# MLP stage: token transposes for the next lot moved ahead of the down projection, with job, bank and semaphore bookkeeping rebuilt around it

A Trainium2 kernel in raw Bass, reviewed for correctness before it was run.

## The reference

~~~python
import numpy as np
import jax
import jax.numpy as jnp
def _softmax(x, axis=-1):
    return jax.nn.softmax(x, axis=axis)
def _gelu(x):
    return jax.nn.gelu(x, approximate=True)
def _silu(x):
    return jax.nn.silu(x)
def _sigmoid(x):
    return jax.nn.sigmoid(x)
def _layernorm(x, axis=-1, eps=1e-05):
    m = jnp.mean(x, axis=axis, keepdims=True)
    v = jnp.var(x, axis=axis, keepdims=True)
    return (x - m) / jnp.sqrt(v + eps)
def _scatter_add(tgt, idx, src, axis=0):
    return tgt.at[idx].add(src)
def _segment_sum(src, seg, n):
    return jax.ops.segment_sum(src, seg, n)
kernel_name = 'mk_vit_tower_postln_d1_tok_img1024_r4_c0a3e3'
def setup_inputs(seed: int=0):
    np.random.seed(seed)
    _w = jnp.asarray
    def _rec_inputs():
        import jax
        import jax.numpy as jnp
        _rk = jax.random.key(seed)
        x = -0.000222058 + 0.999998 * jax.random.normal(jax.random.fold_in(_rk, 1), (16, 3, 256, 256), jnp.float32)
        return x
    x = _rec_inputs()
    def _L0_tok_setup():
        import jax, jax.numpy as jnp
        import numpy as np
        EPS = 1e-09
        def _dw_conv2d(x, kern, stride, pad):
            return jax.lax.conv_general_dilated(x, kern, window_strides=(stride, stride), padding=[(pad[0], pad[0]), (pad[1], pad[1])], dimension_numbers=('NCHW', 'OIHW', 'NCHW'), feature_group_count=x.shape[1])
        key = jax.random.key(seed)
        k1, k2 = jax.random.split(key)
        image = jax.random.normal(k1, (8, 3, 256, 256), dtype=jnp.float32)
        template = jax.random.normal(k2, (3, 31, 31), dtype=jnp.float32)
        return {'image': image, 'template': template, 'stride': 1}
    _L0_tok_all = _L0_tok_setup()
    _L0_tok_in = {k: v for k, v in _L0_tok_all.items() if k in ('template',)}
    del _L0_tok_all
    def _L0_attn_setup():
        import jax, jax.numpy as jnp
        import numpy as np
        B, N, D = (2, 512, 256)
        H, QH, DH = (8, 16, 64)
        SOFTCLAMP = 50.0
        def _rmsnorm(x, w):
            eps = jnp.finfo(x.dtype).eps
            return x * jax.lax.rsqrt(jnp.mean(x * x, axis=-1, keepdims=True) + eps) * w
        def _l2norm(x):
            n = jnp.maximum(jnp.linalg.norm(x, axis=-1, keepdims=True), 1e-12)
            return x / n
        def _mh_rmsnorm(x, gamma):
            scale = (gamma + 1.0) * np.sqrt(x.shape[-1]).astype(np.float32)
            return _l2norm(x) * scale[None, :, None, :]
        key = jax.random.key(seed)
        ks = jax.random.split(key, 7)
        return {'tokens': jax.random.normal(ks[0], (B, N, D), jnp.float32), 'norm_w': jnp.ones((D,), jnp.float32) + 0.02 * jax.random.normal(ks[1], (D,), jnp.float32), 'Wq': 0.02 * jax.random.normal(ks[2], (D, QH * DH), jnp.float32), 'Wkv': 0.02 * jax.random.normal(ks[3], (D, 2 * H * DH), jnp.float32), 'Wout': 0.02 * jax.random.normal(ks[4], (H * DH, D), jnp.float32), 'q_gamma': 0.02 * jax.random.normal(ks[5], (QH, DH), jnp.float32), 'k_gamma': 0.02 * jax.random.normal(ks[6], (H, DH), jnp.float32)}
    _L0_attn_all = _L0_attn_setup()
    _L0_attn_in = {k: v for k, v in _L0_attn_all.items() if k in ('norm_w', 'Wq', 'Wkv', 'Wout', 'q_gamma', 'k_gamma')}
    del _L0_attn_all
    def _L0_ffn_setup():
        import jax, jax.numpy as jnp
        import numpy as np
        D_IN, D_HID = (256, 1024)
        def _ternary(key, shape):
            return jax.random.randint(key, shape, -1, 2).astype(jnp.float32)
        def _tlin(x, w, s):
            return jnp.einsum('bsi,oi->bso', x, w) * s
        key = jax.random.key(seed)
        ks = jax.random.split(key, 12)
        inv = lambda fan: 1.0 / np.sqrt(fan).astype(np.float32)
        return {'x': jax.random.normal(ks[0], (4, 512, D_IN), dtype=jnp.float32), 'w1_w': _ternary(ks[1], (D_HID, D_IN)), 'w1_s': jax.random.uniform(ks[2], (D_HID,), dtype=jnp.float32) * inv(D_IN), 'w2_w': _ternary(ks[3], (D_HID, D_IN)), 'w2_s': jax.random.uniform(ks[4], (D_HID,), dtype=jnp.float32) * inv(D_IN), 'h1_w': _ternary(ks[5], (D_HID, D_HID)), 'h1_s': jax.random.uniform(ks[6], (D_HID,), dtype=jnp.float32) * inv(D_HID), 'h2_w': _ternary(ks[7], (D_HID, D_HID)), 'h2_s': jax.random.uniform(ks[8], (D_HID,), dtype=jnp.float32) * inv(D_HID), 'w3_w': _ternary(ks[9], (D_IN, D_HID)), 'w3_s': jax.random.uniform(ks[10], (D_IN,), dtype=jnp.float32) * inv(D_HID)}
    _L0_ffn_all = _L0_ffn_setup()
    _L0_ffn_in = {k: v for k, v in _L0_ffn_all.items() if k in ('w1_w', 'w1_s', 'w2_w', 'w2_s', 'h1_w', 'h1_s', 'h2_w', 'h2_s', 'w3_w', 'w3_s')}
    del _L0_ffn_all
    return {'x': x, 'L0_tok_template': _L0_tok_in['template'], 'L0_attn_norm_w': _L0_attn_in['norm_w'], 'L0_attn_Wq': _L0_attn_in['Wq'], 'L0_attn_Wkv': _L0_attn_in['Wkv'], 'L0_attn_Wout': _L0_attn_in['Wout'], 'L0_attn_q_gamma': _L0_attn_in['q_gamma'], 'L0_attn_k_gamma': _L0_attn_in['k_gamma'], 'L0_ffn_w1_w': _L0_ffn_in['w1_w'], 'L0_ffn_w1_s': _L0_ffn_in['w1_s'], 'L0_ffn_w2_w': _L0_ffn_in['w2_w'], 'L0_ffn_w2_s': _L0_ffn_in['w2_s'], 'L0_ffn_h1_w': _L0_ffn_in['h1_w'], 'L0_ffn_h1_s': _L0_ffn_in['h1_s'], 'L0_ffn_h2_w': _L0_ffn_in['h2_w'], 'L0_ffn_h2_s': _L0_ffn_in['h2_s'], 'L0_ffn_w3_w': _L0_ffn_in['w3_w'], 'L0_ffn_w3_s': _L0_ffn_in['w3_s']}
def reference(x, L0_tok_template, L0_attn_norm_w, L0_attn_Wq, L0_attn_Wkv, L0_attn_Wout, L0_attn_q_gamma, L0_attn_k_gamma, L0_ffn_w1_w, L0_ffn_w1_s, L0_ffn_w2_w, L0_ffn_w2_s, L0_ffn_h1_w, L0_ffn_h1_s, L0_ffn_h2_w, L0_ffn_h2_s, L0_ffn_w3_w, L0_ffn_w3_s):
    import jax
    import jax.numpy as jnp
    def _L0_tok_ref(image, template, stride):
        import jax, jax.numpy as jnp
        import numpy as np
        EPS = 1e-09
        def _dw_conv2d(x, kern, stride, pad):
            return jax.lax.conv_general_dilated(x, kern, window_strides=(stride, stride), padding=[(pad[0], pad[0]), (pad[1], pad[1])], dimension_numbers=('NCHW', 'OIHW', 'NCHW'), feature_group_count=x.shape[1])
        C, th, tw = template.shape
        pad = (th // 2, tw // 2)
        patch_elements = float(th * tw)
        flat = template.reshape(C, -1)
        mu = flat.mean(axis=-1, keepdims=True)
        sd = flat.std(axis=-1, keepdims=True)
        norm_t = ((flat - mu) / (sd + EPS)).reshape(C, th, tw) / patch_elements
        t_kern = norm_t[:, None]
        result = _dw_conv2d(image, t_kern, stride, pad)
        mean_kern = jnp.full((C, 1, th, tw), 1.0 / patch_elements, dtype=image.dtype)
        m1 = _dw_conv2d(image, mean_kern, stride, pad)
        m2 = _dw_conv2d(image * image, mean_kern, stride, pad)
        std = jnp.sqrt(m2 - m1 * m1)
        result = result / (std + EPS)
        result = result.mean(axis=1)
        result = jnp.where(jnp.isnan(result), jnp.zeros((), result.dtype), result)
        return result
    def _L0_attn_ref(tokens, norm_w, Wq, Wkv, Wout, q_gamma, k_gamma):
        import jax, jax.numpy as jnp
        import numpy as np
        B, N, D = (2, 512, 256)
        H, QH, DH = (8, 16, 64)
        SOFTCLAMP = 50.0
        def _rmsnorm(x, w):
            eps = jnp.finfo(x.dtype).eps
            return x * jax.lax.rsqrt(jnp.mean(x * x, axis=-1, keepdims=True) + eps) * w
        def _l2norm(x):
            n = jnp.maximum(jnp.linalg.norm(x, axis=-1, keepdims=True), 1e-12)
            return x / n
        def _mh_rmsnorm(x, gamma):
            scale = (gamma + 1.0) * np.sqrt(x.shape[-1]).astype(np.float32)
            return _l2norm(x) * scale[None, :, None, :]
        b, n, d = tokens.shape
        x = _rmsnorm(tokens, norm_w)
        q = (x @ Wq).reshape(b, n, QH, DH).transpose(0, 2, 1, 3)
        kv = x @ Wkv
        k = kv[..., :H * DH].reshape(b, n, H, DH).transpose(0, 2, 1, 3)
        v = kv[..., H * DH:].reshape(b, n, H, DH).transpose(0, 2, 1, 3)
        q = _mh_rmsnorm(q, q_gamma)
        k = _mh_rmsnorm(k, k_gamma)
        g = QH // H
        q = q.reshape(b, H, g, n, DH)
        sim = jnp.einsum('bhgid,bhjd->bhgij', q, k)
        sim = jnp.tanh(sim / SOFTCLAMP) * SOFTCLAMP
        sim = sim * DH ** (-0.5)
        neg = -jnp.finfo(sim.dtype).max
        causal = jnp.triu(jnp.ones((n, n), dtype=bool), 1)
        sim = jnp.where(causal, neg, sim)
        attn = jax.nn.softmax(sim, axis=-1)
        out = jnp.einsum('bhgij,bhjd->bhid', attn, v)
        out = out.transpose(0, 2, 1, 3).reshape(b, n, H * DH)
        return out @ Wout
    def _L0_ffn_ref(x, w1_w, w1_s, w2_w, w2_s, h1_w, h1_s, h2_w, h2_s, w3_w, w3_s):
        import jax, jax.numpy as jnp
        import numpy as np
        D_IN, D_HID = (256, 1024)
        def _ternary(key, shape):
            return jax.random.randint(key, shape, -1, 2).astype(jnp.float32)
        def _tlin(x, w, s):
            return jnp.einsum('bsi,oi->bso', x, w) * s
        h = jax.nn.silu(_tlin(x, w1_w, w1_s)) * _tlin(x, w2_w, w2_s)
        h = jax.nn.gelu(_tlin(h, h1_w, h1_s), approximate=False)
        h = jax.nn.gelu(_tlin(h, h2_w, h2_s), approximate=False)
        return _tlin(h, w3_w, w3_s)
    h = _L0_tok_ref(x, L0_tok_template, 1)
    h = _layernorm(h + _L0_attn_ref(h, L0_attn_norm_w, L0_attn_Wq, L0_attn_Wkv, L0_attn_Wout, L0_attn_q_gamma, L0_attn_k_gamma), axis=-1)
    h = _layernorm(h + _L0_ffn_ref(h, L0_ffn_w1_w, L0_ffn_w1_s, L0_ffn_w2_w, L0_ffn_w2_s, L0_ffn_h1_w, L0_ffn_h1_s, L0_ffn_h2_w, L0_ffn_h2_s, L0_ffn_w3_w, L0_ffn_w3_s), axis=-1)
    return h
_drawn_inputs = setup_inputs
def setup_inputs(seed=0):
    import zlib
    import numpy as np
    out = dict(_drawn_inputs(seed))
    spreads = {}
    factors = {'L0_attn_q_gamma': 3.909,
     'L0_attn_k_gamma': 3.965,
     'L0_ffn_w1_w': 8.0,
     'L0_ffn_w1_s': 8.0,
     'L0_ffn_w2_w': 8.0,
     'L0_ffn_w2_s': 8.0,
     'L0_ffn_h1_w': 8.0,
     'L0_ffn_h1_s': 8.0,
     'L0_ffn_h2_w': 8.0,
     'L0_ffn_h2_s': 8.0,
     'L0_ffn_w3_w': 8.0,
     'L0_ffn_w3_s': 8.0}
    for name, (base, spread) in spreads.items():
        noise = np.random.default_rng([zlib.crc32(name.encode()), seed]).standard_normal(out[name].shape)
        drawn = base * np.exp(spread * noise) if base else spread * noise
        out[name] = jnp.asarray(drawn.astype(out[name].dtype))
    for name, factor in factors.items():
        out[name] = (out[name] * factor).astype(out[name].dtype)
    return out
~~~

## The kernel before

This version passed the check below.

Parts that the change does not touch are left out, as marked.

~~~python
from contextlib import ExitStack
import concourse.bass as bass
from concourse import mybir
F32 = mybir.dt.float32
F32R = mybir.dt.float32r
F16 = mybir.dt.float16
I32 = mybir.dt.int32
ALU = mybir.AluOpType
ACT = mybir.ActivationFunctionType
AX_X = mybir.AxisListType.X
P = 128
IMGS, CHANNELS, SIDE = 16, 3, 256
TH = 31
HALF = TH // 2
TAPS = TH * TH
PR, PC = 8, 16
NR, NC = SIDE // PR, SIDE // PC
GI = P // NR
GROUPS = IMGS // GI
RI = 5
CJ = 3
XW = GI * (NR + 4) * NC
SEG = 2 * HALF + 1 + SIDE
SCAN = SIDE + HALF
SUMS = SCAN + 1
XT_W = GI * SEG + HALF
COLS = PR * SIDE
EPS_T = 1e-9
TROWS, TCOLS = TH + 16, TH + 32
def settle(eng, sem):
    eng.sem_inc(sem, 1)
def token_stage(nc, X, XT, TF, TPAD, H, WORDS, WEIGHTS):
    with ExitStack() as ctx:
        sb = lambda name, shape, dt=F32: ctx.enter_context(nc.sbuf_tensor(name, shape, dt))
        sem = lambda name: ctx.enter_context(nc.semaphore(name))
        psum = lambda name, shape: ctx.enter_context(nc.psum_tensor(name, shape, F32))
# ... lines 37 to 93 left out
        LAST = GROUPS * CHANNELS - 1
        def planes(eng, body, first):
            first()
            with eng.Fori(0, GROUPS - 1) as g:
                for c in range(CHANNELS):
                    body(g, c, g * CHANNELS + c, False)
            for c in range(CHANNELS):
                body(GROUPS - 1, c, LAST - CHANNELS + 1 + c, True)
        def after(g, c):
            return (g, c + 1) if c + 1 < CHANNELS else (g + 1, 0)
        @block.sync
        def _(sp):
            sp.dma_start(tmpl, TF).then_inc(s_tload, 16)
            sp.dma_start(xt[:], XT[0, 0].rearrange("p (b w) -> p b w", b=2)).then_inc(s_xt, 16)
            sp.dma_start(xp[:], X[0, 0]).then_inc(s_xp, 16)
            sp.wait_ge(s_tdve, 6)
# ... lines 110 to 119 left out
            def load_xt(g, c, n):
                sp.wait_ge(s_down, n * 4 + 1)
                sp.dma_start(xt[:], XT[g, c].rearrange("p (b w) -> p b w", b=2)).then_inc(s_xt, 16)
            def first():
                load_xt(0, 1, 1)
            def body(g, c, n, last):
                if c == 1:
                    rows = bass.ds(g * (P // GROUPS), P // GROUPS)
# ... lines 128 to 135 left out
            planes(sp, body, first)
            sp.wait_ge(s_store, 16 * GROUPS + 16)
            sp.wait_ge(s_copies, 16 * GROUPS)
        @block.gpsimd
        def _(pool):
            pool.sem_inc(s_lo, 1)
            pool.sem_inc(s_acc, 4)
            pool.sem_inc(s_result, 1)
            pool.memset(ident[:], 0.0).then_inc(s_const, 1)
            pool.memset(tpad, 0.0).then_inc(s_const, 1)
            pool.memset(across_in[:], 0.0).then_inc(s_const, 1)
# ... lines 147 to 149 left out
            def split_lo(c, n):
                pool.wait_ge(s_hi, n + 1)
                pool.tensor_tensor(x_lo[:, c].rearrange("p r g c -> p (r g c)"), xp[:],
                                   x_hi[:, c].rearrange("p r g c -> p (r g c)"),
                                   ALU.subtract).then_inc(s_lo, 1)
            def first():
                split_lo(0, 0)
                for c in range(CHANNELS):
                    pool.wait_ge(s_whi, c + 1)
                    pool.tensor_tensor(w_lo[:, c].rearrange("p i a w -> p (i a) w"), w_raw[c],
                                       w_hi[:, c].rearrange("p i a w -> p (i a) w"),
                                       ALU.subtract).then_inc(s_wlo, 1)
            def body(g, c, n, last):
                if not (last and c == 2):
                    split_lo((c + 1) % CHANNELS, n + 1)
# ... lines 165 to 184 left out
        def _(act):
# ... lines 186 to 188 left out
            def split_hi(c, n):
                act.wait_ge(s_xp, n * 16 + 16)
                act.wait_ge(s_conv, n * 4 + 4)
                act.activation(x_hi[:, c].rearrange("p r g c -> p (r g c)"), xp[:], ACT.Copy).then_inc(s_hi, 1)
            def square(n):
                act.wait_ge(s_xt, n * 16 + 16)
                act.wait_ge(s_down, n * 4 + 1)
                act.activation(xt_sq[:], xt[:], ACT.Square).then_inc(s_sq, 1)
            def regroup(n):
                for k in range(4):
# ... lines 199 to 206 left out
            def turned(n):
                for k in range(8):
# ... lines 209 to 213 left out
                    dst = dst.rearrange("p (a w) -> p a w", a=2)[:, :, TH:SEG]
                    act.activation(dst, turn[:, k % 4], ACT.Copy).then_inc(s_across, 1)
            def moments(n):
                act.wait_ge(s_box, n + 2)
# ... lines 218 to 223 left out
            def bands(c):
                act.wait_ge(s_wraw[c], 16 * PR)
                act.activation(w_hi[:, c].rearrange("p i a w -> p (i a) w"), w_raw[c], ACT.Copy).then_inc(s_whi, 1)
            def first():
                square(0)
# ... lines 229 to 237 left out
                regroup(1)
            def body(g, c, n, last):
                if last and c == 2:
                    return
# ... lines 242 to 249 left out
        def _(dve):
# ... lines 251 to 258 left out
            dve.wait_ge(s_tdve, 2)
            dve.tensor_scalar(tmpl, tmpl, tstat[:, 1:2], None, ALU.subtract).then_inc(s_tdve, 1)
            dve.wait_ge(s_tdve, 3)
            dve.tensor_tensor_reduce(tsq, tmpl, tmpl, 1.0, 0.0, ALU.mult, ALU.add,
# ... lines 263 to 292 left out
            def variance(n):
                dve.wait_ge(s_box, n + 2)
                dve.wait_ge(s_msq, n + 1)
                dve.scalar_tensor_tensor(out=var[:], in0=box[:, 1, :, HALF:SCAN], scalar=1.0 / TAPS,
                                         in1=var[:], op0=ALU.mult, op1=ALU.subtract).then_inc(s_var, 1)
                dve.wait_ge(s_var, 2 * n + 1)
                dve.wait_ge(s_point, n * 3 + 3)
# ... lines 300 to 323 left out
            def first():
# ... lines 325 to 330 left out
                dve.wait_ge(s_wlo, CHANNELS)
            def body(g, c, n, last):
                more = not (last and c == 2)
                scale(n, 0)
# ... lines 335 to 348 left out
        def _(pe):
# ... lines 350 to 379 left out
            def first():
                turn_sums(0, range(8))
            def body(g, c, n, last):
                correlate(c, n, 0)
                if not (last and c == 2):
# ... lines 385 to 391 left out
D, QH, HEADS, DH = SIDE, 16, 8, 64
TOK = SIDE
FB = D // P
EB = HEADS * DH // P
CLAMP = 50.0
HID = 1024
EPS_RMS = 1.1920928955078125e-07
EPS_LN = 1e-5
BANKS = 3
NH = GI * HEADS
SLOTS = (
# ... lines 403 to 411 left out
def first_order():
# ... lines 413 to 416 left out
    return order + [("make", 0, j) for j in (12, 13, 14, 15)]
def attention_order(last):
    order = []
    for n in range(NH + 2):
# ... lines 421 to 439 left out
RMS_AT = 2 * HEADS + 1
CHUNKS = 8
WORD_COLS = 2 * (D // P) * HID + 2 * (HID // P) * HID + (HID // P) * D
CW = WORD_COLS // (GROUPS * CHUNKS)
# ... lines 444 to 447 left out
class Stretch:
    def __init__(self, order, before, ahead):
        self.order, self.before, self.ahead = order, before, ahead
        self.jobs, self.counts = {}, []
# ... lines 452 to 458 left out
    def jobs_before(self, g):
        return g * len(BODY.jobs) + len(FIRST.jobs) if self.before else 0
    def emptied_before(self, g, on):
        return g * BODY.total[on] + FIRST.total[on] if self.before else 0
FIRST = Stretch(first_order(), False, 0)
BODY = Stretch(attention_order(False), True, 1)
FINAL = Stretch(attention_order(True), True, 1)
def every_part(eng, emit):
    emit(FIRST, 0)
    with eng.Fori(0, GROUPS - 1) as g:
        emit(BODY, g)
    emit(FINAL, GROUPS - 1)
def attention_stage(nc, H, WQKV, WO, NW, GQ, GK, WORDS, X1, fine):
    W3 = QH * DH + 2 * HEADS * DH
    KV = QH * DH
    QK = KV + HEADS * DH
    with ExitStack() as ctx:
        sb = lambda name, shape, dt=F32: ctx.enter_context(nc.sbuf_tensor(name, shape, dt))
        sem = lambda name: ctx.enter_context(nc.semaphore(name))
        psum = lambda name, shape: ctx.enter_context(nc.psum_tensor(name, shape, F32))
# ... lines 479 to 560 left out
        WH = W3 // 2
        staged = [buf[:, 0:W3].rearrange("p (f c) -> p f c", f=FB)
                  for buf in (probs[:].rearrange("p a b c -> p (a b c)"), raw[:].rearrange("p a b -> p (a b)"))]
        WPARTS = [(half, f) for half in range(2) for f in range(FB)]
        image = lambda g, img: g * GI + img
        @block.sync
        def _(sp):
# ... lines 568 to 575 left out
            def group(g, run):
                if run is BODY:
                    sp.wait_ge(s_job, run.jobs_before(g))
                    sp.dma_start(hn[:], rows(g + 1)).then_inc(s_hn, 16)
                for c in range(CHUNKS):
# ... lines 581 to 584 left out
                    sp.dma_start(words[:], WORDS[:, bass.ds((g * CHUNKS + c) * CW, CW)].bitcast(I32))\
                      .then_inc(s_words, 16)
                sp.wait_ge(s_x1, g + 1)
                for half in range(2):
                    sp.dma_start(X1[g * 2 + half], h[:, 4 * half:4 * half + 4].rearrange("p a c -> p (a c)"))\
# ... lines 590 to 592 left out
            group(GROUPS - 1, FINAL)
            sp.wait_ge(s_store, 32 * GROUPS + 32)
        @block.gpsimd
        def _(pool):
            pool.memset(ident[:], 0.0).then_inc(s_const, 1)
            pool.memset(mask[:], 1.0).then_inc(s_const, 1)
            pool.memset(neg_half[:], -0.5).then_inc(s_const, 1)
# ... lines 600 to 606 left out
            def emit(run, g):
                for step in run.order:
# ... lines 609 to 616 left out
                    elif kind == "weights":
                        for k, (half, f) in enumerate(WPARTS):
                            pool.wait_ge(s_whi, k + 1)
                            cols = slice(half * WH, half * WH + WH)
                            pool.tensor_tensor(w_lo[:, f, cols], staged[half][:, f], w_hi[:, f, cols].bitcast(F32),
                                               ALU.subtract).then_inc(s_wlo, 1)
                    elif kind == "root":
                        tb = step[2]
# ... lines 625 to 646 left out
        def _(act):
# ... lines 648 to 650 left out
            def read_out(run, g, step):
                act.wait_ge(s_job, run.jobs_before(g) + run.jobs[step] + 1)
                return job[:, run.jobs[step] % BANKS]
            def emit(run, g):
                for step in run.order:
# ... lines 656 to 670 left out
                    elif kind == "turn_h":
# ... lines 672 to 674 left out
                        act.activation(dst, bank.rearrange("p (a r i) -> p a r i", a=4, i=GI),
                                       ACT.Copy).then_inc(s_hthi, 1)
                    elif kind == "make":
                        img, j = step[1], step[2]
                        tb, r = j // 4, j % 4
                        m = image(g, img)
                        if j < 8:
# ... lines 682 to 692 left out
                            if r == 2:
                                t = 2 * m + tb
                                count = run.counts[run.jobs[step]][1]
                                act.wait_ge(s_emptied["act"], run.emptied_before(g, "act") + count)
                                act.wait_ge(s_ss, t + 1)
                                act.activation(squares[:, 0:QK], raw[:, tb], ACT.Square).then_inc(s_sq, 1)
                        elif r < 2:
                            bank = read_out(run, g, step)
# ... lines 701 to 713 left out
                    elif kind == "turn_o":
# ... lines 715 to 718 left out
                        act.activation(dst, bank.rearrange("p (e r a) -> p e r a", e=EB, a=PR),
                                       ACT.Copy).then_inc(s_emptied["act"], 1)
            every_part(act, emit)
        @block.vector
        def _(dve):
# ... lines 724 to 726 left out
            def read_out(run, g, step):
                dve.wait_ge(s_job, run.jobs_before(g) + run.jobs[step] + 1)
                return job[:, run.jobs[step] % BANKS]
            def emit(run, g):
                for step in run.order:
# ... lines 732 to 795 left out
                    elif kind == "project":
# ... lines 797 to 800 left out
                        dve.tensor_tensor(h[:, 2 * k:2 * k + 2], bank, h[:, 2 * k:2 * k + 2], ALU.add)\
                           .then_inc(s_emptied["dve"], 1)
                        dve.wait_ge(s_emptied["dve"], run.emptied_before(g, "dve") + run.counts[run.jobs[step]][1])
                        for a in range(2 * k, 2 * k + 2):
                            ins = dve.bn_stats(stats[:, a], h[:, a])
                        if k == 3:
                            ins.then_inc(s_stats, 1)
                if run.before:
# ... lines 809 to 814 left out
                    for a in range(PR):
                        ins = dve.tensor_scalar(h[:, a], h[:, a], moments[:, a, 0:1], rstd[:, a:a + 1],
                                                ALU.subtract, ALU.mult)
                    ins.then_inc(s_x1, 1)
            every_part(dve, emit)
            chunks = GROUPS * CHUNKS
# ... lines 821 to 828 left out
        def _(pe):
            pe.sem_inc(s_score, 16)
            pe.sem_inc(s_mix, 16)
            pe.wait_ge(s_const, 6)
            def free_bank(run, g, step):
                k = run.jobs[step]
                if k >= BANKS:
                    on, count = run.counts[k - BANKS]
                    pe.wait_ge(s_emptied[on], run.emptied_before(g, on) + count)
                elif k == 0 and run.before:
                    for on in s_emptied:
                        pe.wait_ge(s_emptied[on], run.emptied_before(g, on))
                return job[:, k % BANKS]
            def emit(run, g):
                for step in run.order:
                    kind = step[0]
                    if kind == "turn_h":
# ... lines 846 to 849 left out
                        for a in range(4):
                            ins = pe.transpose(bank[:, a * P:(a + 1) * P], hn[:, 4 * half + a, f * P:(f + 1) * P], ident[:])
                        ins.then_inc(s_job, 1)
                    elif kind == "make":
                        img, j = step[1], step[2]
                        tb, r = j // 4, j % 4
                        bank = free_bank(run, g, step)
                        if j < 8:
                            if j == 0 and ("turn_h", 3) in run.jobs and img in (0, GI):
                                pe.wait_ge(s_emptied["dve"], run.emptied_before(g, "dve") + run.counts[run.jobs["turn_h", 3]][1])
                            if run is FIRST and j in (0, 2):
                                pe.wait_ge(s_wlo, 2 if j == 0 else len(WPARTS))
                            terms = [(f, x, w) for f in range(FB) for x, w in ((ht_hi, w_hi), (ht_hi, w_lo), (ht_lo, w_hi))]
                            for t, (f, x, w) in enumerate(terms):
                                ins = pe.matmul(bank, x[:, f, img % GI, P * tb:P * tb + P], w[:, f, 512 * r:512 * r + 512],
                                                start=(t == 0), stop=(t == len(terms) - 1))
                            ins.then_inc(s_job, 1)
                        else:
                            tb -= 2
                            pe.wait_ge(s_qn, image(g, img) * 2 + tb + 1)
                            for e in range(4):
# ... lines 871 to 875 left out
                                ins = pe.transpose(bank[:, e * P:(e + 1) * P], src, ident[:])
                            ins.then_inc(s_job, 1)
                    elif kind == "score":
                        n = step[1]
# ... lines 880 to 904 left out
                    elif kind == "turn_o":
# ... lines 906 to 909 left out
                        for e in range(EB):
                            ins = pe.transpose(bank[:, e * P:(e + 1) * P], rows[:, e * P:(e + 1) * P], ident[:])
                        ins.then_inc(s_job, 1)
                    elif kind == "project":
                        k = step[1]
                        bank = free_bank(run, g, step)
                        if k == 0:
                            pe.wait_ge(s_emptied["act"], run.emptied_before(g, "act") + run.total["act"])
                            if run is not FIRST:
                                pe.wait_ge(s_wout, 16)
                        for a in range(2):
                            for e in range(EB):
                                ins = pe.matmul(bank[:, a * D:(a + 1) * D],
                                                ot[:, e, 2 * k + a].rearrange("p r i -> p (r i)"), w_out[:, e],
                                                start=(e == 0), stop=(e == EB - 1), skip_group_check=True)
                        ins.then_inc(s_job, 1)
            every_part(pe, emit)
KD, KH = D // P, HID // P
HT = 4 * P
SA = HT // P
RING = 8
UNITS = 3 * KH
def mlp_jobs():
    order = [("turn", f) for f in range(KD)]
    order += [(w, m) for m in range(KH) for w in ("gate", "up")]
    order += [("mid1", m) for m in range(KH)] + [("mid2", m) for m in range(KH)]
    order += [("down", s) for s in range(SA // 2)]
    reader = {"turn": "dve", "gate": "act", "up": "up", "mid1": "gelu", "mid2": "gelu", "down": "dve"}
    reads, jobs, after = {"act": 0, "dve": 0, "gelu": 0, "up": 0}, {}, []
    for step in order:
        reads[reader[step[0]]] += 1
        jobs[step] = len(jobs)
        after.append((reader[step[0]], reads[reader[step[0]]]))
    return order, jobs, after, reads
def mlp_stage(nc, X1, WORDS, S1, S2, SH1, SH2, S3, OUT, fine):
    order, jobs, after, reads = mlp_jobs()
    NJ = len(order)
    with ExitStack() as ctx:
        sb = lambda name, shape, dt=F32: ctx.enter_context(nc.sbuf_tensor(name, shape, dt))
        sem = lambda name: ctx.enter_context(nc.semaphore(name))
        ident = sb("ident_c", [P, P])
        neg_half = sb("neg_half_c", [P, SA])
        w1 = sb("w1", [P, KD, HID], F32R)
        w2 = sb("w2", [P, KD, HID], F32R)
        wh1 = sb("wh1", [P, KH, HID], F32R)
        wh2 = sb("wh2", [P, KH, HID], F32R)
        w3 = sb("w3", [P, KH, D], F32R)
        s1 = sb("s1", [P, KH])
        s2 = sb("s2", [P, KH])
        sh1 = sb("sh1", [P, KH])
        sh2 = sb("sh2", [P, KH])
        s3 = sb("s3", [P, D])
        x1 = sb("x1_c", [P, 2, SA, D])
        xt = [sb("xt_hi", [P, KD, HT], F32R), sb("xt_lo", [P, KD, HT], F32R)]
        gate = sb("gate", [P, 2, HT])
        raw = sb("raw_c", [P, 4, HT])
        ha = [sb("ha_hi", [P, KH, HT], F32R), sb("ha_lo", [P, KH, HT], F32R)]
        hb = [sb("hb_hi", [P, KH, HT], F32R), sb("hb_lo", [P, KH, HT], F32R)]
        y = sb("y", [P, SA, D])
        stats = sb("stats_c", [P, SA, 6])
        moments = sb("moments_c", [P, SA, 2])
        rstd = sb("rstd_c", [P, SA])
        ring = ctx.enter_context(nc.psum_tensor("ring", [P, RING, 512], F32))
        s_settle = sem("c_settle")
        s_const = sem("c_const")
        s_scales = sem("c_scales")
        s_w = {n: sem("c_" + n) for n in ("w1", "w2", "wh1", "wh2", "w3")}
        s_x1 = [sem("c_x1_even"), sem("c_x1_odd")]
        s_job = sem("c_job")
        s_eact = sem("c_eact")
        s_edve = sem("c_edve")
        s_turned = sem("c_turned")
        s_up = sem("c_up")
        s_gelu = sem("c_gelu")
        s_hi = sem("c_hi")
        s_lo = sem("c_lo")
        s_sum = sem("c_sum")
        s_stats = sem("c_stats")
        s_aggr = sem("c_aggr")
        s_eps = sem("c_eps")
        s_rstd = sem("c_rstd")
        s_norm = sem("c_norm")
        s_free = sem("c_free")
        s_store = sem("c_store")
        block = ctx.enter_context(nc.Block())
        LOTS = GROUPS * 2
        flat = lambda ap: ap.rearrange("p a c -> p (a c)")
        OUTV = OUT.rearrange("(g i) (r s w) c -> g s r i (w c)", i=GI, r=NR, s=2)
        @block.sync
        def _(sp):
            sp.dma_start(flat(x1[:, 0]), X1[0]).then_inc(s_x1[0], 16)
            for dst, src in ((s1, S1), (s2, S2), (sh1, SH1), (sh2, SH2), (s3, S3)):
                sp.dma_start(dst[:], src).then_inc(s_scales, 16)
            first = 0
            for name, dst in (("w1", w1), ("w2", w2), ("wh1", wh1), ("wh2", wh2), ("w3", w3)):
                size = flat(dst[:]).shape[1]
                sp.dma_start(flat(dst[:]).bitcast(F32), WORDS[:, first:first + size]).then_inc(s_w[name], 16)
                first += size
            sp.dma_start(flat(x1[:, 1]), X1[1]).then_inc(s_x1[1], 16)
            def store(g, half):
                sp.wait_ge(s_norm, g * 2 + half + 1)
                for r in range(0, NR, 8):
                    sp.dma_start(OUTV[g, half, r:r + 8], y[r * GI:(r + 8) * GI].rearrange("p a c -> p (a c)"))\
                      .then_inc(s_store, 16)
            with sp.Fori(0, GROUPS - 1) as g:
                for half in range(2):
                    store(g, half)
                    sp.dma_start(flat(x1[:, half]), X1[g * 2 + half + 2]).then_inc(s_x1[half], 16)
            for half in range(2):
                store(GROUPS - 1, half)
            sp.wait_ge(s_store, 64 * LOTS + 64)
        @block.gpsimd
        def _(pool):
            pool.memset(ident[:], 0.0).then_inc(s_const, 1)
            pool.memset(neg_half[:], -0.5).then_inc(s_const, 1)
            pool.wait_ge(s_const, 2)
            pool.affine_select(out=ident[:], in_=ident[:], compare_op=ALU.not_equal, fill=1.0, base=0,
                               pattern=[[-1, P]], channel_multiplier=1).then_inc(s_const, 1)
            pool.sem_inc(s_lo, 4)
            with pool.Fori(0, LOTS) as lot:
                for u in range(UNITS):
                    pool.wait_ge(s_hi, lot * UNITS + u + 1)
                    dst = hb if KH <= u < 2 * KH else ha
                    pool.tensor_tensor(dst[1][:, u % KH], raw[:, u % 4], dst[0][:, u % KH].bitcast(F32),
                                       ALU.subtract).then_inc(s_lo, 1)
                pool.wait_ge(s_aggr, lot + 1)
                settle(pool, s_settle)
                pool.tensor_scalar(rstd[:], moments[:, :, 1], EPS_LN, None, ALU.add).then_inc(s_eps, 1)
                pool.wait_ge(s_eps, lot + 1)
                pool.tensor_tensor(rstd[:], rstd[:], neg_half[:], ALU.pow).then_inc(s_rstd, 1)
        @block.scalar
        def _(act):
            act.sem_inc(s_store, 64)
            act.wait_ge(s_scales, 80)
            def lot(n):
                for step in order:
                    kind, m = step
                    if kind in ("up", "down"):
                        continue
                    act.wait_ge(s_job, n * NJ + jobs[step] + 1)
                    bank = ring[:, (jobs[step] + parity * NJ) % RING]
                    if kind == "turn":
                        act.activation(xt[0][:, m], bank, ACT.Copy).then_inc(s_turned, 1)
                    elif kind == "gate":
                        if m >= 2:
                            act.wait_ge(s_up, n * KH + m - 1)
                        act.activation(gate[:, m % 2], bank, ACT.Silu, scale=s1[:, m:m + 1]).then_inc(s_eact, 1)
                    else:
                        u = m + (KH if kind == "mid1" else 2 * KH)
                        scale = sh1 if kind == "mid1" else sh2
                        act.wait_ge(s_lo, n * UNITS + u + 1)
                        act.activation(raw[:, u % 4], bank, ACT.Gelu, scale=scale[:, m:m + 1]).then_inc(s_gelu, 1)
            with act.Fori(0, GROUPS) as g:
                for parity in range(2):
                    lot(g * 2 + parity)
        @block.vector
        def _(dve):
            dve.sem_inc(s_free, 1)
            dve.wait_ge(s_scales, 80)
            def split_hi(n, u):
                dst = hb if KH <= u < 2 * KH else ha
                dve.tensor_copy(dst[0][:, u % KH], raw[:, u % 4]).then_inc(s_hi, 1)
            def lot(n):
                for f in range(KD):
                    dve.wait_ge(s_turned, n * KD + f + 1)
                    dve.tensor_tensor(xt[1][:, f], ring[:, (jobs["turn", f] + parity * NJ) % RING],
                                      xt[0][:, f].bitcast(F32), ALU.subtract).then_inc(s_edve, 1)
                for m in range(KH):
                    step = ("up", m)
                    dve.wait_ge(s_job, n * NJ + jobs[step] + 1)
                    dve.wait_ge(s_eact, n * reads["act"] + after[jobs["gate", m]][1])
                    dve.wait_ge(s_lo, n * UNITS + m + 1)
                    dve.scalar_tensor_tensor(out=raw[:, m % 4], in0=ring[:, (jobs[step] + parity * NJ) % RING],
                                             scalar=s2[:, m:m + 1], in1=gate[:, m % 2],
                                             op0=ALU.mult, op1=ALU.mult).then_inc(s_up, 1)
                    dve.wait_ge(s_up, n * KH + m + 1)
                    split_hi(n, m)
                for u in range(KH, UNITS):
                    dve.wait_ge(s_gelu, n * 2 * KH + u - KH + 1)
                    split_hi(n, u)
                dve.wait_ge(s_store, n * 64 + 64)
                for s in range(SA // 2):
                    step = ("down", s)
                    dve.wait_ge(s_job, n * NJ + jobs[step] + 1)
                    bank = ring[:, (jobs[step] + parity * NJ) % RING].rearrange("p (a c) -> p a c", a=2)
                    by = s3[:].rearrange("p (a c) -> p a c", a=1).to_broadcast([P, 2, D])
                    dve.tensor_tensor(y[:, 2 * s:2 * s + 2], bank, by, ALU.mult).then_inc(s_edve, 1)
                dve.wait_ge(s_edve, n * reads["dve"] + reads["dve"])
                dve.wait_ge(s_x1[parity], g * 16 + 16)
                ins = dve.tensor_tensor(y[:], y[:], x1[:, parity], ALU.add)
                ins.then_inc(s_sum, 1)
                dve.wait_ge(s_sum, n + 1)
                if parity == 1:
                    dve.sem_inc(s_free, 1)
                for a in range(SA):
                    ins = dve.bn_stats(stats[:, a], y[:, a])
                ins.then_inc(s_stats, 1)
                dve.wait_ge(s_stats, n + 1)
                settle(dve, s_settle)
                for a in range(SA):
                    ins = dve.bn_aggr(moments[:, a], stats[:, a])
                ins.then_inc(s_aggr, 1)
                dve.wait_ge(s_rstd, n + 1)
                for a in range(SA):
                    ins = dve.tensor_scalar(y[:, a], y[:, a], moments[:, a, 0:1], rstd[:, a:a + 1],
                                            ALU.subtract, ALU.mult)
                ins.then_inc(s_norm, 1)
            with dve.Fori(0, GROUPS) as g:
                for parity in range(2):
                    lot(g * 2 + parity)
        @block.tensor
        def _(pe):
            pe.wait_ge(s_const, 3)
            def free_bank(g, parity, step):
                k = jobs[step] + parity * NJ
                if k >= RING:
                    reader, count = after[(k - RING) % NJ]
                    if k - RING >= NJ:
                        count += reads[reader]
                    read = {"act": s_eact, "gelu": s_gelu, "up": s_up, "dve": s_edve}[reader]
                    pe.wait_ge(read, g * 2 * reads[reader] + count)
                elif k == 0:
                    pe.wait_ge(s_free, g + 1)
                return ring[:, k % RING]
            def product(bank, pairs, exact):
                start = True
                for left, right in pairs:
                    both = [(left, x) for x in right] if isinstance(right, tuple) else [(x, right) for x in left]
                    for a, b in both:
                        if not exact:
                            a, b = a.bitcast(F32), b.bitcast(F32)
                        ins = pe.matmul(bank, a, b, start=start, stop=False, skip_group_check=True)
                        start = False
                return ins
            def lot(g, parity, exact):
                n = g * 2 + parity
                for step in order:
                    kind, m = step
                    cols = slice(m * P, m * P + P)
                    bank = free_bank(g, parity, step)
                    if kind == "turn":
                        if m == 0:
                            pe.wait_ge(s_x1[parity], g * 16 + 16)
                        for a in range(SA):
                            ins = pe.transpose(bank[:, a * P:(a + 1) * P], x1[:, parity, a, cols], ident[:])
                    elif kind in ("gate", "up"):
                        w = w1 if kind == "gate" else w2
                        if m == 0:
                            pe.wait_ge(s_w["w1" if kind == "gate" else "w2"], 16)
                            pe.wait_ge(s_edve, n * reads["dve"] + KD)
                        ins = product(bank, [(w[:, k, cols], (xt[0][:, k], xt[1][:, k])) for k in range(KD)], exact)
                    elif kind in ("mid1", "mid2"):
                        w, src = (wh1, ha) if kind == "mid1" else (wh2, hb)
                        if m == 0:
                            pe.wait_ge(s_w["wh1" if kind == "mid1" else "wh2"], 16)
                        first = 0 if kind == "mid1" else KH
                        def pairs():
                            for k in range(KH):
                                if m == 0:
                                    pe.wait_ge(s_lo, n * UNITS + first + k + 5)
                                yield w[:, k, cols], (src[0][:, k], src[1][:, k])
                        ins = product(bank, pairs(), exact)
                    else:
                        if m == 0:
                            pe.wait_ge(s_w["w3"], 16)
                        for a in range(2):
                            t = (2 * m + a) * P
                            def pairs():
                                for k in range(KH):
                                    if m == 0 and a == 0:
                                        pe.wait_ge(s_lo, n * UNITS + 2 * KH + k + 5)
                                    yield (ha[0][:, k, t:t + P], ha[1][:, k, t:t + P]), w3[:, k]
                            ins = product(bank[:, a * D:(a + 1) * D], pairs(), exact)
                    ins.then_inc(s_job, 1)
            def lots(exact):
                with pe.Fori(0, GROUPS) as g:
                    for parity in range(2):
                        lot(g, parity, exact)
            some_fine = pe.value_load(fine[0:1, 0:1], min_val=0, max_val=1 << 12)
            with pe.If(some_fine < 1):
                lots(True)
            with pe.Else():
                lots(False)
TENSORS = {
    "x_patches": [GROUPS, CHANNELS, P, XW], "x_columns": [GROUPS, CHANNELS, P, 2 * XT_W],
    "template": [CHANNELS, TAPS], "w_qkv": [P, FB, QH * DH + 2 * HEADS * DH], "w_attn_out": [P, EB, D],
    "norm_w": [P, FB], "q_gamma": [P, HEADS], "k_gamma": [P, HEADS],
    "hidden_weights": [P, WORD_COLS],
    "w1_s": [P, KH], "w2_s": [P, KH], "h1_s": [P, KH], "h2_s": [P, KH], "w3_s": [P, D],
}
def vit_tower(nc, t, out):
    padded = nc.dram_tensor("padded_template", [CHANNELS, TROWS * TCOLS], F32, kind="Internal").ap()
    h = nc.dram_tensor("tokens", [GROUPS, P, COLS], F32, kind="Internal").ap()
    x1 = nc.dram_tensor("attended", [GROUPS * 2, P, COLS // 2], F32, kind="Internal").ap()
    words = nc.dram_tensor("hidden_words", [P, WORD_COLS], F32, kind="Internal").ap()
    with nc.sbuf_tensor("fine", [P, 1], I32) as fine:
        token_stage(nc, t["x_patches"], t["x_columns"], t["template"], padded, h, words, t["hidden_weights"])
        attention_stage(nc, h, t["w_qkv"], t["w_attn_out"], t["norm_w"], t["q_gamma"], t["k_gamma"], words, x1, fine)
        mlp_stage(nc, x1, words, t["w1_s"], t["w2_s"], t["h1_s"], t["h2_s"], t["w3_s"], out, fine)
def kernel(x, L0_tok_template, L0_attn_norm_w, L0_attn_Wq, L0_attn_Wkv, L0_attn_Wout, L0_attn_q_gamma,
           L0_attn_k_gamma, L0_ffn_w1_w, L0_ffn_w1_s, L0_ffn_w2_w, L0_ffn_w2_s, L0_ffn_h1_w, L0_ffn_h1_s,
           L0_ffn_h2_w, L0_ffn_h2_s, L0_ffn_w3_w, L0_ffn_w3_s):
    import numpy as np
    import concourse.bacc as bacc
    from concourse.bass_utils import run_bass_kernel_spmd
# ... lines 1215 to 1226 left out
    arrays = {
# ... lines 1228 to 1233 left out
        "k_gamma": np.tile(w(L0_attn_k_gamma).T, (2, 1)),
# ... lines 1235 to 1239 left out
        "w3_s": np.tile(w(L0_ffn_w3_s), (P, 1)),
# ... lines 1241 to 1243 left out
    tensors = {k: nc.dram_tensor(k + "_in", shape, F32, kind="ExternalInput").ap() for k, shape in TENSORS.items()}
    out = nc.dram_tensor("out", [IMGS, SIDE, D], F32, kind="ExternalOutput").ap()
# ... lines 1246 to 1249 left out
~~~

## The change

The MLP stage used to open each lot by transposing its tokens and splitting them into high and low parts, so the PE waited on ScalarE and VectorE before the first gate product. The change transposes lot 0's tokens once up front, then transposes each following lot's tokens between `mid2` and `down` of the lot before it. The split then overlaps the down projection. The eight-bank ring is shifted by the two opening jobs, `s_free` gives way to per-reader bank waits with pre-credited semaphores, and the final lot is peeled so that it skips the transposes.

~~~diff
--- before.py
+++ after.py
@@ -929,22 +929,23 @@
 SA = HT // P
 RING = 8
 UNITS = 3 * KH
 def mlp_jobs():
-    order = [("turn", f) for f in range(KD)]
-    order += [(w, m) for m in range(KH) for w in ("gate", "up")]
+    order = [(w, m) for m in range(KH) for w in ("gate", "up")]
     order += [("mid1", m) for m in range(KH)] + [("mid2", m) for m in range(KH)]
+    order += [("turn", f) for f in range(KD)]
     order += [("down", s) for s in range(SA // 2)]
-    reader = {"turn": "dve", "gate": "act", "up": "up", "mid1": "gelu", "mid2": "gelu", "down": "dve"}
-    reads, jobs, after = {"act": 0, "dve": 0, "gelu": 0, "up": 0}, {}, []
+    taker = {"turn": "tokens", "gate": "act", "up": "up", "mid1": "gelu", "mid2": "gelu", "down": "dve"}
+    taken, jobs, after = dict.fromkeys(taker.values(), 0), {}, []
     for step in order:
-        reads[reader[step[0]]] += 1
+        taken[taker[step[0]]] += 1
         jobs[step] = len(jobs)
-        after.append((reader[step[0]], reads[reader[step[0]]]))
-    return order, jobs, after, reads
+        after.append((taker[step[0]], taken[taker[step[0]]]))
+    return order, jobs, after, taken
 def mlp_stage(nc, X1, WORDS, S1, S2, SH1, SH2, S3, OUT, fine):
-    order, jobs, after, reads = mlp_jobs()
+    order, jobs, after, taken = mlp_jobs()
     NJ = len(order)
+    DOWN, GELU = taken["dve"], taken["gelu"]
     with ExitStack() as ctx:
         sb = lambda name, shape, dt=F32: ctx.enter_context(nc.sbuf_tensor(name, shape, dt))
         sem = lambda name: ctx.enter_context(nc.semaphore(name))
         ident = sb("ident_c", [P, P])
@@ -978,8 +979,9 @@
         s_job = sem("c_job")
         s_eact = sem("c_eact")
         s_edve = sem("c_edve")
         s_turned = sem("c_turned")
+        s_tokens = sem("c_tokens")
         s_up = sem("c_up")
         s_gelu = sem("c_gelu")
         s_hi = sem("c_hi")
         s_lo = sem("c_lo")
@@ -988,13 +990,22 @@
         s_aggr = sem("c_aggr")
         s_eps = sem("c_eps")
         s_rstd = sem("c_rstd")
         s_norm = sem("c_norm")
-        s_free = sem("c_free")
         s_store = sem("c_store")
         block = ctx.enter_context(nc.Block())
         LOTS = GROUPS * 2
         flat = lambda ap: ap.rearrange("p a c -> p (a c)")
+        def job_done(n, step):
+            return KD + n * NJ + jobs[step] + 1
+        def bank_of(parity, step):
+            return ring[:, (KD + parity * NJ + jobs[step]) % RING]
+        def every_lot(eng, lot):
+            with eng.Fori(0, GROUPS - 1) as g:
+                for parity in range(2):
+                    lot(g, parity, False)
+            for parity in range(2):
+                lot(GROUPS - 1, parity, parity == 1)
         OUTV = OUT.rearrange("(g i) (r s w) c -> g s r i (w c)", i=GI, r=NR, s=2)
         @block.sync
         def _(sp):
             sp.dma_start(flat(x1[:, 0]), X1[0]).then_inc(s_x1[0], 16)
@@ -1040,17 +1051,23 @@
         @block.scalar
         def _(act):
             act.sem_inc(s_store, 64)
             act.wait_ge(s_scales, 80)
-            def lot(n):
+            def turn_hi(bank, f):
+                act.activation(xt[0][:, f], bank, ACT.Copy).then_inc(s_turned, 1)
+            for f in range(KD):
+                act.wait_ge(s_job, f + 1)
+                turn_hi(ring[:, f], f)
+            def lot(g, parity, last):
+                n = g * 2 + parity
                 for step in order:
                     kind, m = step
-                    if kind in ("up", "down"):
+                    if kind in ("up", "down") or (last and kind == "turn"):
                         continue
-                    act.wait_ge(s_job, n * NJ + jobs[step] + 1)
-                    bank = ring[:, (jobs[step] + parity * NJ) % RING]
+                    act.wait_ge(s_job, job_done(n, step))
+                    bank = bank_of(parity, step)
                     if kind == "turn":
-                        act.activation(xt[0][:, m], bank, ACT.Copy).then_inc(s_turned, 1)
+                        turn_hi(bank, m)
                     elif kind == "gate":
                         if m >= 2:
                             act.wait_ge(s_up, n * KH + m - 1)
                         act.activation(gate[:, m % 2], bank, ACT.Silu, scale=s1[:, m:m + 1]).then_inc(s_eact, 1)
@@ -1058,50 +1075,53 @@
                         u = m + (KH if kind == "mid1" else 2 * KH)
                         scale = sh1 if kind == "mid1" else sh2
                         act.wait_ge(s_lo, n * UNITS + u + 1)
                         act.activation(raw[:, u % 4], bank, ACT.Gelu, scale=scale[:, m:m + 1]).then_inc(s_gelu, 1)
-            with act.Fori(0, GROUPS) as g:
-                for parity in range(2):
-                    lot(g * 2 + parity)
+            every_lot(act, lot)
         @block.vector
         def _(dve):
-            dve.sem_inc(s_free, 1)
+            dve.sem_inc(s_edve, DOWN)
+            dve.sem_inc(s_gelu, GELU)
             dve.wait_ge(s_scales, 80)
             def split_hi(n, u):
                 dst = hb if KH <= u < 2 * KH else ha
                 dve.tensor_copy(dst[0][:, u % KH], raw[:, u % 4]).then_inc(s_hi, 1)
-            def lot(n):
-                for f in range(KD):
-                    dve.wait_ge(s_turned, n * KD + f + 1)
-                    dve.tensor_tensor(xt[1][:, f], ring[:, (jobs["turn", f] + parity * NJ) % RING],
-                                      xt[0][:, f].bitcast(F32), ALU.subtract).then_inc(s_edve, 1)
+            def turn_lo(bank, f):
+                dve.tensor_tensor(xt[1][:, f], bank, xt[0][:, f].bitcast(F32), ALU.subtract).then_inc(s_tokens, 1)
+            for f in range(KD):
+                dve.wait_ge(s_turned, f + 1)
+                turn_lo(ring[:, f], f)
+            def lot(g, parity, last):
+                n = g * 2 + parity
                 for m in range(KH):
                     step = ("up", m)
-                    dve.wait_ge(s_job, n * NJ + jobs[step] + 1)
-                    dve.wait_ge(s_eact, n * reads["act"] + after[jobs["gate", m]][1])
+                    dve.wait_ge(s_job, job_done(n, step))
+                    dve.wait_ge(s_eact, n * taken["act"] + after[jobs["gate", m]][1])
                     dve.wait_ge(s_lo, n * UNITS + m + 1)
-                    dve.scalar_tensor_tensor(out=raw[:, m % 4], in0=ring[:, (jobs[step] + parity * NJ) % RING],
+                    dve.scalar_tensor_tensor(out=raw[:, m % 4], in0=bank_of(parity, step),
                                              scalar=s2[:, m:m + 1], in1=gate[:, m % 2],
                                              op0=ALU.mult, op1=ALU.mult).then_inc(s_up, 1)
                     dve.wait_ge(s_up, n * KH + m + 1)
                     split_hi(n, m)
                 for u in range(KH, UNITS):
-                    dve.wait_ge(s_gelu, n * 2 * KH + u - KH + 1)
+                    dve.wait_ge(s_gelu, GELU + n * GELU + u - KH + 1)
                     split_hi(n, u)
+                if not last:
+                    for f in range(KD):
+                        dve.wait_ge(s_turned, KD + n * KD + f + 1)
+                        turn_lo(bank_of(parity, ("turn", f)), f)
                 dve.wait_ge(s_store, n * 64 + 64)
                 for s in range(SA // 2):
                     step = ("down", s)
-                    dve.wait_ge(s_job, n * NJ + jobs[step] + 1)
-                    bank = ring[:, (jobs[step] + parity * NJ) % RING].rearrange("p (a c) -> p a c", a=2)
+                    dve.wait_ge(s_job, job_done(n, step) - (KD if last else 0))
+                    bank = bank_of(parity, step).rearrange("p (a c) -> p a c", a=2)
                     by = s3[:].rearrange("p (a c) -> p a c", a=1).to_broadcast([P, 2, D])
                     dve.tensor_tensor(y[:, 2 * s:2 * s + 2], bank, by, ALU.mult).then_inc(s_edve, 1)
-                dve.wait_ge(s_edve, n * reads["dve"] + reads["dve"])
+                dve.wait_ge(s_edve, DOWN + n * DOWN + DOWN)
                 dve.wait_ge(s_x1[parity], g * 16 + 16)
                 ins = dve.tensor_tensor(y[:], y[:], x1[:, parity], ALU.add)
                 ins.then_inc(s_sum, 1)
                 dve.wait_ge(s_sum, n + 1)
-                if parity == 1:
-                    dve.sem_inc(s_free, 1)
                 for a in range(SA):
                     ins = dve.bn_stats(stats[:, a], y[:, a])
                 ins.then_inc(s_stats, 1)
                 dve.wait_ge(s_stats, n + 1)
@@ -1113,25 +1133,24 @@
                 for a in range(SA):
                     ins = dve.tensor_scalar(y[:, a], y[:, a], moments[:, a, 0:1], rstd[:, a:a + 1],
                                             ALU.subtract, ALU.mult)
                 ins.then_inc(s_norm, 1)
-            with dve.Fori(0, GROUPS) as g:
-                for parity in range(2):
-                    lot(g * 2 + parity)
+            every_lot(dve, lot)
         @block.tensor
         def _(pe):
             pe.wait_ge(s_const, 3)
-            def free_bank(g, parity, step):
-                k = jobs[step] + parity * NJ
-                if k >= RING:
-                    reader, count = after[(k - RING) % NJ]
-                    if k - RING >= NJ:
-                        count += reads[reader]
-                    read = {"act": s_eact, "gelu": s_gelu, "up": s_up, "dve": s_edve}[reader]
-                    pe.wait_ge(read, g * 2 * reads[reader] + count)
-                elif k == 0:
-                    pe.wait_ge(s_free, g + 1)
-                return ring[:, k % RING]
+            def free_bank(n, parity, step):
+                k = jobs[step] - RING
+                on, count = after[k % NJ]
+                lots = 0 if k >= 0 else -1
+                before = {"act": 0, "up": 0, "dve": DOWN, "gelu": GELU, "tokens": KD}[on]
+                on_sem = {"act": s_eact, "gelu": s_gelu, "up": s_up, "dve": s_edve, "tokens": s_tokens}[on]
+                pe.wait_ge(on_sem, n * taken[on] + (before + lots * taken[on] + count))
+                return bank_of(parity, step)
+            def turn(bank, x, f):
+                for a in range(SA):
+                    ins = pe.transpose(bank[:, a * P:(a + 1) * P], x[:, a, f * P:f * P + P], ident[:])
+                ins.then_inc(s_job, 1)
             def product(bank, pairs, exact):
                 start = True
                 for left, right in pairs:
                     both = [(left, x) for x in right] if isinstance(right, tuple) else [(x, right) for x in left]
@@ -1140,24 +1159,26 @@
                             a, b = a.bitcast(F32), b.bitcast(F32)
                         ins = pe.matmul(bank, a, b, start=start, stop=False, skip_group_check=True)
                         start = False
                 return ins
-            def lot(g, parity, exact):
+            def lot(g, parity, last, exact):
                 n = g * 2 + parity
                 for step in order:
                     kind, m = step
+                    if last and kind == "turn":
+                        continue
                     cols = slice(m * P, m * P + P)
-                    bank = free_bank(g, parity, step)
+                    bank = free_bank(n, parity, step)
                     if kind == "turn":
                         if m == 0:
-                            pe.wait_ge(s_x1[parity], g * 16 + 16)
-                        for a in range(SA):
-                            ins = pe.transpose(bank[:, a * P:(a + 1) * P], x1[:, parity, a, cols], ident[:])
-                    elif kind in ("gate", "up"):
+                            pe.wait_ge(s_x1[1 - parity], (g + parity) * 16 + 16)
+                        turn(bank, x1[:, 1 - parity], m)
+                        continue
+                    if kind in ("gate", "up"):
                         w = w1 if kind == "gate" else w2
                         if m == 0:
                             pe.wait_ge(s_w["w1" if kind == "gate" else "w2"], 16)
-                            pe.wait_ge(s_edve, n * reads["dve"] + KD)
+                            pe.wait_ge(s_tokens, n * KD + KD)
                         ins = product(bank, [(w[:, k, cols], (xt[0][:, k], xt[1][:, k])) for k in range(KD)], exact)
                     elif kind in ("mid1", "mid2"):
                         w, src = (wh1, ha) if kind == "mid1" else (wh2, hb)
                         if m == 0:
@@ -1181,11 +1202,12 @@
                                     yield (ha[0][:, k, t:t + P], ha[1][:, k, t:t + P]), w3[:, k]
                             ins = product(bank[:, a * D:(a + 1) * D], pairs(), exact)
                     ins.then_inc(s_job, 1)
             def lots(exact):
-                with pe.Fori(0, GROUPS) as g:
-                    for parity in range(2):
-                        lot(g, parity, exact)
+                every_lot(pe, lambda g, parity, last: lot(g, parity, last, exact))
+            pe.wait_ge(s_x1[0], 16)
+            for f in range(KD):
+                turn(ring[:, f], x1[:, 0], f)
             some_fine = pe.value_load(fine[0:1, 0:1], min_val=0, max_val=1 << 12)
             with pe.If(some_fine < 1):
                 lots(True)
             with pe.Else():
~~~

## The check

The check is the build for the chip, then a run in the instruction-level simulator with its race detector on. The run must end, and the outputs must be finite and agree with the reference within bounds. The ways it can end:

A. it passes
B. a data race: two accesses to the same memory (SBUF, PSUM or DRAM) that nothing orders, a PSUM bank conflict among them
C. a semaphore race: a wait that different increments can meet, or an increment or clear that is not ordered with a wait and can change what the wait sees
D. deadlock or hang: instructions wait on each other for ever, whether the build finds the cycle, the simulator stops, or the run times out
E. NaN or inf turns up in an output or on the way
F. wrong values: finite, but they differ from the reference by more than the check allows
G. a read of memory that was never written or still holds another tile's data, or an access out of bounds
H. the build refuses the kernel: no space, an operand or instruction that the hardware rules do not allow, or a check of the builder such as low-precision accumulation
I. the chip stops the program with an error

## The review, before the run

Constants: KD=2, KH=8, SA=4, UNITS=24, GROUPS=4, so there are 8 lots. The order is 16 gate/up jobs (0–15), mid1 16–23, mid2 24–31, turn 32–33, down 34–35. NJ=36, `DOWN`=2, `GELU`=16.

**Bank placement.** `bank_of` is `(KD + parity * NJ + jobs[step]) % RING`. A group advances 72 jobs, and 72 % 8 = 0, so parity alone fixes the bank. Lot 0 starts at bank 2, lot 1 at bank 6, lot 2 at bank 2. Eight jobs earlier is always the previous holder, also across lots: lot 1 job 0 is bank 6, and so is lot 0 job 28.

**`free_bank` across lots.**
- Jobs 0–3 map to mid2 4–7 and wait `s_gelu >= 16n + 13..16`. With the 16 credited, lot n-1 reaches exactly those values.
- Jobs 4–5 map to turn and wait `s_tokens >= 2n+1, 2n+2`, which lot n-1's `turn_lo` produces after the two opening ones.
- Jobs 6–7 map to down and wait `s_edve >= 2n+1, 2n+2`, matching the credit of 2.
- For k >= 0, `s_eact` and `s_up` use 8n+count, and `s_gelu` uses 16n+16+count. All agree.

**Doubtful place: lot 0 jobs 6 and 7.** They overwrite banks 0 and 1, which held the opening turns, yet their formula waits on `s_edve`, already satisfied by the credit. The order comes from gate 0: `pe.wait_ge(s_tokens, n * KD + KD)` needs both opening `turn_lo` reads, which themselves follow ScalarE's reads through `s_turned`. Closed.

**Mixed increments on `s_gelu`.** VectorE credits 16 and ScalarE adds the rest. PE job 0 waits for 13 before any product, so ScalarE's first Gelu follows the credit through `s_job`. No ScalarE increment can stand in for it. `s_edve` is incremented by VectorE alone.

**`xt` reuse.** ScalarE rewrites `xt[0]` only after the turn job's `s_job`, behind every gate/up product of lot n in PE order. VectorE rewrites `xt[1]` after `s_turned`. Gate 0 of lot n+1 waits `s_tokens >= 2n+4`, the right total.

**`x1` reuse.** The prefetch waits `s_x1[1 - parity] >= (g + parity) * 16 + 16`. Parity 0 needs group g's odd half, and parity 1 needs group g+1's even half. The largest wait is 64, met by one load plus three reloads per half. A reload follows `s_norm` of the lot that used the half. That lot's transposes were earlier, and VectorE's add precedes the norm.

**Deadlock.** In lot (g,1) the PE needs the reload issued after `store(g, 0)`, which needs only lot (g,0)'s norm. VectorE finishes that norm before touching lot (g,1). SP issues the reload before blocking on `store(g, 1)`. ScalarE and VectorE both take turn after the mid2 work, as the PE does.

**Final lot.** All three engines skip turn. Only down comes later, and its wait subtracts KD: 287 and 288, against a total of 2 + 288 - 2 = 288. Bank positions still count the skipped slots, and their prior holders are mid2 2 and 3, as the wait says.

**Unchanged and still ordered.**
- `raw` slots through `s_lo`, and `gate` through `s_up`.
- `ha` is rewritten by the next lot only after VectorE has waited for down.
- `y` is guarded by `s_store`, at 64 per lot.
- `rstd` and `moments` go through `s_aggr` and `s_rstd`.

**PSUM.** Each transpose job fills its own bank. Down's two column halves run one after the other, so the second start cannot hurt the first; the Trainium skill's PSUM page says a start clears written bits, not data.

**Build.** No `reads` or `s_free` reference remains, and the semaphore count is equal. `KD + n * NJ` puts an integer to the left of a loop expression, which should be supported. Arithmetic and dtypes are the same as before.

Least trust: the pre-credited waits in lot 0, whose real protection is the `s_tokens` wait.

A 91%, B 2%, C 2%, D 2%, E 0.5%, F 1%, G 0.5%, H 1%, I 0%.

Forecast: A

## The result

The version passed the check.

## Why

The new order survives because its wait counts and bank positions agree in the first, steady and last lots.

**Ring positions.** `bank_of` uses `(KD + parity * NJ + jobs[step]) % RING`. With KD=2 and NJ=36, two lots advance 72 jobs, a multiple of 8, so for a given step parity alone fixes the bank. `k = jobs[step] - RING` then names the bank's previous holder in every lot after the first. Dropping `KD` from `bank_of` alone would leave successive holders eight jobs apart. Lot 0's jobs 0 and 1 would then take banks 0 and 1, and gate 0's `s_tokens` wait would still order them after the reads of the opening transposes.

**Lot 0.** Jobs 0–5 use banks 2–7, which hold nothing from this stage yet. Their waits are met by the credits, or by the opening `turn_lo` increments for jobs 4–5. Jobs 6 and 7 take banks 0 and 1, used by the opening transposes, but `free_bank` asks for `s_edve` at 1 and 2, already credited. What protects them first is `pe.wait_ge(s_tokens, n * KD + KD)` at gate 0: it needs both opening subtractions, and each of those follows ScalarE's copy through `s_turned`. Waiting there for only one token job would have exposed the second slice of `xt`, which gate 0's product reads. Bank 1 would still have been covered, because job 5's own bank wait asks for `s_tokens` at 2 before job 7.

**Credits.** PE job 0 waits for `s_gelu` at 13, which only VectorE's `dve.sem_inc(s_gelu, GELU)` can meet. ScalarE's first Gelu comes later through `s_job`, so its increments cannot be mistaken for the credit. Without the credit, the PE waits at job 0 and ScalarE's Gelus lie behind that job, so the stage hangs.

**Reload of `x1`.** In lot (g, 1) the PE's turn comes before down and waits for group g+1's even half. SP issues that reload right after `store(g, 0)` and before `store(g, 1)`, so it needs only the norm of lot (g, 0). Moving the reload behind both stores would close a cycle. SP would wait for the norm of lot (g, 1), that norm for down, down for the turn ahead of it in PE order, and the turn for the reload. The old order had no turn inside a lot that read the next lot's tokens.

**`xt` reuse.** Turn follows every gate and up product of its lot in PE order, and ScalarE and VectorE write `xt` only behind `s_job` and `s_turned`. The next gate 0 waits for `s_tokens` at 2n+4, which is the full total.

**Last lot.** PE, ScalarE and VectorE all skip turn. The PE issues 2 + 8·36 − 2 = 288 increments in all. `job_done(n, step) - (KD if last else 0)` waits for 287 and 288. Without the subtraction the waits would be 289 and 290, and VectorE would never proceed.

**Not settled.** The PE runs one arm of `If(some_fine < 1)`; nothing shown says which, so one arm is not run as far as the evidence goes. The arms share the same waits and differ in the bitcast only. The pass does not isolate which ordering carried each place; that rests on the code. Whether the stage became faster is not shown.

## On a chip

The pass does not show how the ScalarE functions behave on silicon: the Trainium skill's "ScalarE: Activation LUTs" page says results come from piecewise tables generated to an error budget, with a load at each switch of table set. It also does not show whether overlapping the transposes with the down projection saves time; nothing shown measures that.

## The review in hindsight

The review was right, and its deciding step was not to accept the `free_bank` formula at face value for lot 0. It noticed that jobs 6 and 7 wait on a semaphore already credited, and found a real guard in gate 0's `s_tokens` wait, though it did not say that the bank waits of jobs 4 and 5, for `s_tokens` at 1 and 2, also stand ahead of jobs 6 and 7. It then checked the last lot's waits against the total of 288 and traced the `x1` reload through SP's order.

Another small gap is that it treated the exact and fine arms as one program without saying that a run takes only one of them. This does not affect the forecast, since the job order and semaphore waits are common to both.

## What to carry to other kernels

When a producer job is moved into the previous trip, recompute each bank's previous holder and each wait's total for the first, steady and last trips separately. Where a pre-credited semaphore satisfies a wait, look for the other wait that truly protects the buffer. Check that the prefetch's own source is reloaded by a queue that does not first wait for the trip doing the prefetch. When the last trip skips jobs, lower every later absolute count on a semaphore that the skipped jobs would have raised, leave the other counts alone, and keep bank positions consistent.
